# A change to a kernel

A Trainium2 kernel in raw Bass. Each change is traced through the code before it is run; then its result is given, and at the end why.

## The inputs

From the reference program:

~~~python
kernel_name = 'mk_adj_ffn_d1_adj_r2_e5c3f9'
_drawn_inputs = setup_inputs
def setup_inputs(seed: int=0):
    np.random.seed(seed)
    _w = jnp.asarray
    def _rec_inputs():
        import jax
        import jax.numpy as jnp
        _gk = jax.random.key(seed)
        x = -0.0002928 + 1 * jax.random.normal(jax.random.fold_in(_gk, 1), (2048, 512), jnp.float32)
        _w = (1.0 + jnp.arange(2048, dtype=jnp.float32)) ** (-0.5)
        _w = _w / _w.mean()
        _pij = jnp.clip(0.0078125 * _w[:, None] * _w[None, :], 0.0, 1.0)
        _a = jax.random.uniform(jax.random.fold_in(_gk, 2), (2048, 2048)) < _pij
        _af = _a.astype(jnp.float32)
        adj = _af
        return (x, adj)
    x, adj = _rec_inputs()
    def _L0_gnn_setup():
        import jax, jax.numpy as jnp
        import numpy as np
        N = 2048
        D_IN = 512
        H = 16
        DH = D_IN // H
        ALPHA = 0.2
        MASK_VAL = -65500.0
        key = jax.random.key(seed)
        ks = jax.random.split(key, 7)
        x = jax.random.normal(ks[0], (N, D_IN), dtype=jnp.float32)
        adj = jax.random.randint(ks[1], (N, N), 0, 2).astype(jnp.float32)
        s = 1.0 / np.sqrt(D_IN)
        W_seq = jax.random.normal(ks[2], (D_IN, D_IN), dtype=jnp.float32) * s
        a1 = jax.random.normal(ks[3], (DH,), dtype=jnp.float32) / np.sqrt(DH)
        a2 = jax.random.normal(ks[4], (DH,), dtype=jnp.float32) / np.sqrt(DH)
        W_out = jax.random.normal(ks[5], (D_IN, D_IN), dtype=jnp.float32) * s
        b_out = jax.random.normal(ks[6], (D_IN,), dtype=jnp.float32) * 0.01
        return {'x': x, 'adj': adj, 'W_seq': W_seq, 'a1': a1, 'a2': a2, 'W_out': W_out, 'b_out': b_out}
    _L0_gnn_all = _L0_gnn_setup()
    _L0_gnn_in = {k: v for k, v in _L0_gnn_all.items() if k in ('W_seq', 'a1', 'a2', 'W_out', 'b_out')}
    del _L0_gnn_all
    def _L0_ffn_setup():
        import jax, jax.numpy as jnp
        import numpy as np
        NUM_EXPERTS = 8
        CAPACITY_FACTOR = 1.0
        key = jax.random.key(seed)
        k1, k2, k3, k4 = jax.random.split(key, 4)
        B, S, D, E, F = (8, 1024, 512, NUM_EXPERTS, 2048)
        x = jax.random.normal(k1, (B, S, D), dtype=jnp.float32)
        router_w = jax.random.normal(k2, (D, E), dtype=jnp.float32) * D ** (-0.5)
        w1 = jax.random.normal(k3, (E, D, F), dtype=jnp.float32) * D ** (-0.5)
        w2 = jax.random.normal(k4, (E, F, D), dtype=jnp.float32) * F ** (-0.5)
        return {'x': x, 'router_w': router_w, 'w1': w1, 'w2': w2}
    _L0_ffn_all = _L0_ffn_setup()
    _L0_ffn_in = {k: v for k, v in _L0_ffn_all.items() if k in ('router_w', 'w1', 'w2')}
    del _L0_ffn_all
    return {'x': x, 'adj': adj, 'L0_gnn_W_seq': _L0_gnn_in['W_seq'], 'L0_gnn_a1': _L0_gnn_in['a1'], 'L0_gnn_a2': _L0_gnn_in['a2'], 'L0_gnn_W_out': _L0_gnn_in['W_out'], 'L0_gnn_b_out': _L0_gnn_in['b_out'], 'L0_ffn_router_w': _L0_ffn_in['router_w'], 'L0_ffn_w1': _L0_ffn_in['w1'], 'L0_ffn_w2': _L0_ffn_in['w2']}
def setup_inputs(seed=0):
    import zlib
    import numpy as np
    out = dict(_drawn_inputs(seed))
    spreads = {}
    factors = {'L0_gnn_b_out': 4.136}
    for name, (base, spread) in spreads.items():
        noise = np.random.default_rng([zlib.crc32(name.encode()), seed]).standard_normal(out[name].shape)
        drawn = base * np.exp(spread * noise) if base else spread * noise
        out[name] = jnp.asarray(drawn.astype(out[name].dtype))
    for name, factor in factors.items():
        out[name] = (out[name] * factor).astype(out[name].dtype)
    return out
~~~

## The kernel

This version passes the check below. Parts that the changes do not touch are left out, as marked.

~~~python
from contextlib import ExitStack
import concourse.bass as bass
from concourse import mybir
ALU = mybir.AluOpType
ACT = mybir.ActivationFunctionType
AX = mybir.AxisListType
F32 = mybir.dt.float32
BF16 = mybir.dt.bfloat16
F16 = mybir.dt.float16
I32 = mybir.dt.int32
U8 = mybir.dt.uint8
F8 = mybir.dt.float8e4
U32 = mybir.dt.uint32
F32R = mybir.dt.float32r
P = 128
EPS = 1e-5
# ... lines 17 to 21 left out
OFF = 4096
# ... lines 23 to 31 left out
    def done(self, ins):
        ins.then_inc(self.sem, 1)
        self.n += 1
        self.eng.wait_ge(self.sem, self.base + self.n)
def in_pairs(eng, tiles, first, last, body, steps=None, per=0, by=2):
    for t in range(first):
        body(t, t % by)
    loops = (tiles - first) // by
    if steps:
        start, steps.n, before = steps.base, 0, steps.n
        start = start + before
    with eng.Fori(0, loops) as i:
        for k in range(by):
            if steps:
                steps.base, steps.n = start + i * (by * per) + k * per, 0
            body(i * by + (first + k), k)
            assert not steps or steps.n == per, (steps.n, per)
    if steps:
        steps.base, steps.n = start + loops * by * per, 0
    for t in range(tiles, last):
        body(t, t % by)
def gnn_moe(nc, x, adj, W_seq, a1, a2, W_out, b_out, router_w, w1, w2, out):
    N, D = x.shape
    DH = a1.shape[0]
    H = D // DH
    E, _, F = w1.shape
    C = N // E
    T = N // P
    DK = D // P
    FT = F // P
    CT = C // P
    GP = FT // 2
    WC = 4
    FC = FT // WC
    DC = DH + 1
    VC = 2 * DC
# ... lines 68 to 73 stand in the diff
    s1T_dram = nc.dram_tensor("s1T_dram", (H, N), F32, kind="Internal").ap()
    slots_dram = nc.dram_tensor("slots_dram", (E * C, ROW), F32, kind="Internal").ap()
    with ExitStack() as ctx:
        def sem(name):
            return ctx.enter_context(nc.semaphore(name))
        CONST = 14336
        SIZE = 212608
        arena = ctx.enter_context(nc.sbuf_tensor("arena", [P, SIZE // 4], F32))
        cursor = [0]
        start_of = {}
        def at(offset, name, shape, dt):
            size = {F32: 4, F32R: 4, I32: 4, U32: 4, BF16: 2, F16: 2, U8: 1, F8: 1}[dt]
            n = size
            for s in shape[1:]:
                n *= s
            start_of[name] = offset
            cursor[0] = offset + (n + 31) // 32 * 32
            assert cursor[0] <= SIZE, (name, cursor[0])
            return nc.alloc_sbuf_tensor_at(name, shape, dt, offset=ARENA + offset)
        def after(name, shape, dt):
            return at(cursor[0], name, shape, dt)
# ... lines 95 to 98 left out
        ones_b = after("ones_b", [P, P], BF16)
        earlier_b = after("earlier_b", [P, P], BF16)
        a_bc = after("a_bc", [P, 2, DH], F32)
# ... lines 102 to 114 left out
        tile_stats = after("tile_stats", [P, T, 6], F32)
        rstd = after("rstd", [P, T], F32)
        newton = [after(f"newton{k}", [P, T], F32) for k in range(2)]
        deg = after("deg", [P, 2], F32)
        lonely = after("lonely", [P, 2], F32)
        router_sb = after("router_sb", [P, DK, E], F32)
        rden = after("rden", [P, 2, H], F32)
        logits = after("logits", [P, T, E], F32)
        rank8 = after("rank8", [P, E], F32)
        first8 = after("first8", [P, E], F32)
        rank8_i = after("rank8_i", [P, E], I32)
        first8_i = after("first8_i", [P, E], I32)
        slot_i = after("slot_i", [P, T], U32)
# ... lines 128 to 130 left out
        MAIN = cursor[0]
# ... lines 132 to 134 left out
        hid = after("hid", [P, T, H, DC], F32)
# ... lines 136 to 150 left out
        wseq_sb = at(start_of["a_row0"], "wseq_sb", [P, DK, D], F32)
        w_score = after("w_score", [P, DK, 2 * H], F32)
        assert cursor[0] <= start_of["mask0"]
        x_in = [at(start_of["mask0"] + k * D * 4, f"x_in{k}", [P, D], F32) for k in range(XB)]
        HC = D // 2
        wcat_hi = at(start_of["above0"], "wcat_hi", [P, DK, 2, HC + H], F32R)
        wcat_lo = after("wcat_lo", [P, DK, 2, HC + H], F32R)
        xnT_hi = [after(f"xnT_hi{k}", [P, DK, P], F32R) for k in range(2)]
        xnT_lo = [after(f"xnT_lo{k}", [P, DK, P], F32R) for k in range(2)]
        assert cursor[0] <= start_of["hid"]
        s1T = at(start_of["mask0"], "s1T", [H, N], F32)
        assert cursor[0] + 6 * H * T * 4 <= SIZE
        sumB = [after(f"sumB{k}", [P, H, T], F32) for k in range(6)]
        rows = at(MAIN, "rows", [P, T, ROW], F32)
        heads = [after(f"heads{k}", [P, D], F32) for k in range(2)]
        headsT = [after(f"headsT{k}", [P, DK, P], F32) for k in range(2)]
# ... lines 167 to 173 stand in the diff
            return raw, after(f"{name}_hi", shape, F32R), lo
        W_BASE = SIZE - 2 * WC * 2 * FC * D * 4
        w2_raw, w2_hi, w2_lo = zip(*(parts(W_BASE + c * 2 * FC * D * 4, f"w2_{c}", [P, FC, D]) for c in range(WC)))
        w1_raw, w1_hi, w1_lo = zip(*(parts(W_BASE + (WC + c) * 2 * FC * D * 4, f"w1_{c}", [P, DK, F // WC]) for c in range(WC)))
        xT_hi = [at(CONST, "xT_hi0", [P, DK, C], F32R), after("xT_hi1", [P, DK, C], F32R)]
        xT_lo = [after(f"xT_lo{k}", [P, DK, C], F32R) for k in range(2)]
        h_raw, h_hi, h_lo = parts(cursor[0], "h", [P, FT, C])
        slot_rows = [after("slot_rows0", [P, ROW], F32)]
        slot_rows += [after(f"slot_rows{k}", [P, ROW], F32) for k in range(1, 2 * CT)]
        slot_xn = [after(f"slot_xn{k}", [P, D], F32) for k in range(CT)]
# ... lines 184 to 193 stand in the diff
        consts = sem("consts")
        wseq_in, a_in, slot_init_out = sem("wseq_in"), sem("a_in"), sem("slot_init_out")
        x_loaded = [sem(f"x_loaded{k}") for k in range(XB)]
        adj_loaded = [sem(f"adj_loaded{k}") for k in range(2)]
# ... lines 198 to 201 left out
        wseq_hi_ready, wseq_ready, w_score_ready = sem("wseq_hi_ready"), sem("wseq_ready"), sem("w_score_ready")
# ... lines 203 to 207 left out
        var_ready, dev_ready = sem("var_ready"), sem("dev_ready")
# ... lines 209 to 216 left out
        heads_ready, heads_turned, headsT_ready = sem("heads_ready"), sem("heads_turned"), sem("headsT_ready")
        proj_product, z_ready, ez_ready = sem("proj_product"), sem("z_ready"), sem("ez_ready")
        mean_ready, row_ready = sem("mean_ready"), sem("row_ready")
        xn2_ready, xn2_turned, xn2T_ready = sem("xn2_ready"), sem("xn2_turned"), sem("xn2T_ready")
        logit_product, logits_ready, x1_out = sem("logit_product"), sem("logits_ready"), sem("x1_out")
        top_gap, top_exp, onehot_ready = sem("top_gap"), sem("top_exp"), sem("onehot_ready")
        counts_ready, slots_ready, scattered = sem("counts_ready"), sem("slots_ready"), sem("scattered")
# ... lines 224 to 232 left out
        def wait_apart(eng, sem, count):
            wait(eng, sem, count)
            if not isinstance(count, int):
                eng.sem_inc(waited, 1)
        def times_a(eng, i):
            half = slice(i // 2 * (D // 2), (i // 2 + 1) * (D // 2))
            for d in range(DK):
                ins = eng.tensor_tensor(w_times_a[:, i, d, :].rearrange("p (h c) -> p h c", c=DH),
# ... lines 241 to 259 stand in the diff
                         slot_init[:].unsqueeze(1).broadcast_to([P, T, ROW])).then_inc(slot_init_out, 16)
            sp.wait_ge(s1T_ready, 4)
            sp.dma_start(s1T_dram, s1T[:]).then_inc(s1T_out, 16)
            sp.wait_ge(s1T_out, 16)
            sp.wait_ge(slot_init_out, 16)
            sp.wait_ge(seq_ready, T)
            def load_a(h, k):
                wait(sp, mask_ready, (h - 1) * T)
                sp.dma_start(a_row[k][:], s1T_dram[bass.ds(h, 1), :].broadcast_to([P, N])).then_inc(a_row_in[k], 16)
            in_pairs(sp, H, 2, H, load_a)
            sp.dma_start(wout_sb[:], W_out.rearrange("(k p) n -> p k n", p=P)).then_inc(post_in, 16)
            sp.dma_start(bout_bc[:], b_out.rearrange("(o d) -> o d", o=1).broadcast_to([P, D])).then_inc(post_in, 16)
            sp.wait_ge(head_summed, 2 * H)
# ... lines 273 to 321 left out
        def _(pool):
# ... lines 323 to 327 left out
            pool.affine_select(out=ident[:], in_=ident[:], compare_op=ALU.not_equal, fill=1.0, base=0,
                               pattern=[[-1, P]], channel_multiplier=1).then_inc(consts, 1)
            pool.memset(slot_init[:].bitcast(I32)[:, D + 1:D + 2], OFF).then_inc(consts, 1)
            pool.wait_ge(consts, 3)
            pool.tensor_copy(ident_b[:], ident[:]).then_inc(consts, 1)
            pool.affine_select(out=earlier_b[:], in_=ones_b[:], compare_op=ALU.is_gt, fill=0.0, base=0,
                               pattern=[[1, P]], channel_multiplier=-1).then_inc(consts, 1)
            pool.iota(first8_i[:], pattern=[[-1, E]], base=E, channel_multiplier=0).then_inc(consts, 1)
            pool.iota(rank8_i[:], pattern=[[C, E]], base=0, channel_multiplier=0).then_inc(consts, 1)
            pool.wait_ge(wseq_in, 16)
            pool.wait_ge(a_in, 48)
            for i in range(2, 4):
                times_a(pool, i).then_inc(wa_products, 1)
# ... lines 341 to 349 stand in the diff
            for e in range(E):
                for c in range(CT):
                    n = e * CT + c
                    pool.wait_ge(y_ready, n + 1)
                    pool.indirect_dma_start(out, bass.IndirectOffsetOnAxis(slot_rows[n % (2 * CT)][:].bitcast(U32)[:, D + 1:D + 2], 0),
                                            y[c][:], None, bounds_check=N - 1, oob_is_err=False).then_inc(y_out[c], 16)
            for c in range(CT):
# ... lines 357 to 364 stand in the diff
                    wait(act, adj_turned1, t - 1)
                    act.wait_ge(adj_loaded[k], (t // 2 + 1) * 16 if isinstance(t, int) else (t - k) * 8 + 16)
                    act.activation(adj_b[k][:], adj_in[k][:], ACT.Copy, accum_out=deg[:, k:k + 1]).then_inc(deg_ready, 1)
# ... lines 368 to 373 stand in the diff
                    act.activation(xnT_hi[q][:].rearrange("p a b -> p (a b)"), ps[:, q, :], ACT.Copy).then_inc(xnT_hi_ready, 1)
                    act.wait_ge(adj_turned0, t)
                    act.activation(adjT[:, 0:T // 2, bass.ds((t - 1) * P, P)],
                                   ps[:, 4, :].bitcast(BF16).rearrange("p (j i) -> p j i", i=P), ACT.Copy).then_inc(adjT_half0, 1)
                if live(t, 3, T):
                    act.wait_ge(seq_product, t - 2)
                    act.activation(seq[:, bass.ds(t - 3, 1), :].rearrange("p o (g c) -> p (o g) c", g=2), ps[:, 2 + 4 * q:4 + 4 * q, 0:HC], ACT.Copy)
                    act.activation(scores[:, bass.ds(t - 3, 1), :].rearrange("p o (g h) -> p (o g) h", g=2),
                                   ps[:, 2 + 4 * q:4 + 4 * q, HC:HC + H], ACT.Copy).then_inc(seq_ready, 1)
            in_pairs(act, T, XB, T + 3, prepare, by=XB)
            act.wait_ge(var_ready, 1)
            act.activation(newton[1][:], newton[0][:], ACT.Sqrt).then_inc(dev_ready, 1)
# ... lines 386 to 416 left out
            def post(t, k):
                q = 1 - k
                if live(t, 0, T):
                    act.wait_ge(heads_turned, t + 1)
                    wait(act, proj_product, t - 1)
                    act.activation(headsT[k][:].rearrange("p a b -> p (a b)"), ps[:, k, :], ACT.Copy).then_inc(headsT_ready, 1)
                if live(t, 5, T):
                    act.wait_ge(xn2_turned, t - 4)
                    wait(act, logit_product, t - 6)
                    act.activation(xn2T[q][:].rearrange("p a b -> p (a b)"), ps[:, 4 + q, :], ACT.Copy).then_inc(xn2T_ready, 1)
                if live(t, 3, T):
                    act.wait_ge(z_ready, t - 2)
                    wait(act, row_ready, t - 4)
                    act.activation(ez[q][:], z[q][:], ACT.Exp).then_inc(ez_ready, 1)
                if live(t, 4, T):
                    act.wait_ge(mean_ready, t - 3)
# ... lines 433 to 443 stand in the diff
                    act.activation(xT_hi[k][:, :, c * P:(c + 1) * P],
                                   ps[:, 6 + c, :].rearrange("p (a b) -> p a b", b=P), ACT.Copy).then_inc(xT_hi_ready, 1)
            def first_part(hi, raw, loaded, e):
                act.wait_ge(loaded, e * 16 + 16)
                act.activation(hi[:], raw[:], ACT.Copy).then_inc(w_hi_ready, 1)
            def expert(e, k, more):
                for g in range(GP):
                    act.wait_ge(h_product, e * GP + g + 1)
                    for dst in (h_raw, h_hi):
                        ins = act.activation(dst[:, 2 * g:2 * g + 2, :].rearrange("p a b -> p (a b)"), ps[:, g % 4, :], ACT.Gelu_apprx_tanh)
                    ins.then_inc(h_hi_ready, 1)
# ... lines 455 to 465 left out
            with act.Fori(1, E // 2 - 1) as i:
                expert(i * 2, 0, True)
                expert(i * 2 + 1, 1, True)
            expert(E - 2, 0, True)
            expert(E - 1, 1, False)
        @block.vector
        def _(dve):
            steps = Steps(dve, dve_step)
            def copy(dst, src):
                return dve.tensor_scalar(dst, src, 1.0, None, ALU.mult)
# ... lines 476 to 515 stand in the diff
                if live(t, 1, T):
                    dve.wait_ge(xnT_hi_ready, t)
                    wait(dve, seq_product, t - 2)
                    dve.tensor_tensor(xnT_lo[q][:].rearrange("p a b -> p (a b)"), ps[:, q, :],
                                      xnT_hi[q][:].rearrange("p a b -> p (a b)").bitcast(F32), ALU.subtract).then_inc(xnT_ready, 1)
# ... lines 521 to 526 stand in the diff
                        ins = sum_w_times_a(i)
                    steps.done(ins)
                    ws = w_score[:].rearrange("p k (g h) -> p k g h", g=2)
# ... lines 530 to 536 stand in the diff
            dve.wait_ge(bmax_turned, 1)
            steps.done(dve.tensor_reduce(bmaxT[:], ps[0:H, 4, 0:P], AX.X, ALU.max))
            dve.tensor_scalar(bdiag[:], ident[0:H, 0:H], bmaxT[:, 0:1], None, ALU.mult).then_inc(bdiag_ready, 1)
            dve.wait_ge(bmax_spread, 1)
            steps.done(dve.tensor_copy(B_bc[:], ps[:, 5, 0:H]))
            B_all = B_bc[:].unsqueeze(2).broadcast_to([P, H, T])
            s1 = scores[:, :, 0:H].rearrange("p t h -> p h t")
            s2 = scores[:, :, H:2 * H].rearrange("p t h -> p h t")
            dve.tensor_tensor(sumB[0][:], s2, B_all, ALU.subtract).then_inc(args_ready, 1)
            steps.done(dve.tensor_tensor(sumB[1][:], s1, B_all, ALU.add))
# ... lines 547 to 570 left out
            def combine(h):
                for half in range(2):
                    s = slice(half * T // 2, (half + 1) * T // 2)
                    dve.wait_ge(lo_ready, h * 2 + half + 1)
                    ins = dve.tensor_tensor(both[:, s, :], node_ps[:, s, 0:VC], both[:, s, :], ALU.add).then_inc(sums_free, 1)
# ... lines 576 to 637 left out
            def post(t, k):
# ... lines 639 to 642 left out
                if live(t, 0, T):
                    hd = hid[:, bass.ds(t, 1), :, :].rearrange("p o h c -> p (o h) c")
                    steps.done(dve.reciprocal(rden[:, k, :], hd[:, :, DH]))
                    wait(dve, heads_turned, t - 1)
                    dve.tensor_tensor(heads[k][:].rearrange("p (h c) -> p h c", c=DH), hd[:, :, 0:DH],
                                      rden[:, k, :].unsqueeze(2).broadcast_to([P, H, DH]), ALU.mult).then_inc(heads_ready, 1)
                if live(t, 3, T):
                    dve.wait_ge(proj_product, t - 2)
                    dve.tensor_tensor(z[q][:], ps[:, 2 + q, :], bout_bc[:], ALU.add).then_inc(z_ready, 1)
                if live(t, 4, T):
                    if isinstance(t, int) and t == 4:
                        dve.wait_ge(rows_in, 16 * ROW_LOADS)
                    row = rows[:, bass.ds(t - 4, 1), 0:D].rearrange("p o d -> p (o d)")
                    dve.wait_ge(ez_ready, t - 3)
                    steps.done(dve.tensor_scalar(ez[k][:], ez[k][:], 1.0, -1.0, ALU.min, ALU.add))
# ... lines 658 to 703 stand in the diff
                    wait(dve, sx_turned, (e - 1) * CT + c + 1)
                    r = slot_rows[CT * k + c]
                    dve.tensor_scalar(slot_xn[c][:], r[:, 0:D], r[:, D + 2:D + 3], r[:, D + 3:D + 4], ALU.subtract, ALU.mult).then_inc(sx_ready, 1)
            def second_part(lo, raw, hi, count):
                dve.wait_ge(w_hi_ready, count)
                dve.tensor_tensor(lo[:], raw[:], hi[:].bitcast(F32), ALU.subtract).then_inc(w_ready, 1)
            def turn_slots(e, k):
                for c in range(CT):
                    s = slice(c * P, (c + 1) * P)
                    dve.wait_ge(xT_hi_ready, e * CT + c + 1)
                    dve.tensor_tensor(xT_lo[k][:, :, s], ps[:, 6 + c, :].rearrange("p (a b) -> p a b", b=P),
                                      xT_hi[k][:, :, s].bitcast(F32), ALU.subtract).then_inc(xT_ready, 1)
            def expert(e, k, more):
# ... lines 717 to 728 left out
                for c in range(CT):
# ... lines 730 to 732 left out
                    dve.scalar_tensor_tensor(out=y[c][:], in0=ps[:, 4 + c, :], scalar=r[:, D:D + 1], in1=r[:, 0:D],
                                             op0=ALU.mult, op1=ALU.add).then_inc(y_ready, 1)
            for c in range(WC):
# ... lines 736 to 740 left out
            with dve.Fori(1, E // 2 - 1) as i:
                expert(i * 2, 0, True)
                expert(i * 2 + 1, 1, True)
            expert(E - 2, 0, True)
            expert(E - 1, 1, False)
# ... lines 746 to 752 stand in the diff
                ins.then_inc(ready, 1)
            def product(dst, a_hi, a_lo, b_hi, b_lo, first, last):
                for n, (a, b) in enumerate(((a_hi, b_hi), (a_hi, b_lo), (a_lo, b_hi))):
                    ins = pe.matmul(dst, a, b, start=first and n == 0, stop=last and n == 2, skip_group_check=True)
                return ins
            def prepare(t, k):
                q = 1 - k
                if live(t, 1, T):
# ... lines 761 to 764 left out
                    for half, (left, turned) in enumerate(((adjT_half0, adj_turned0), (adjT_half1, adj_turned1))):
                        wait(pe, left, t - 1)
                        bank = ps[:, 4 + half, :].bitcast(BF16)
                        for j in range(T // 2):
                            jt = half * (T // 2) + j
                            ins = pe.transpose(bank[:, j * P:(j + 1) * P], adj_b[q][:, jt * P:(jt + 1) * P], ident_b[:])
                        ins.then_inc(turned, 1)
                if live(t, 2, T):
# ... lines 773 to 778 left out
                    for g in range(2):
                        for d in range(DK):
                            ins = product(ps[:, 2 + 4 * k + g, 0:HC + H], xnT_hi[k][:, d, :], xnT_lo[k][:, d, :],
# ... lines 782 to 789 left out
            for g in range(4):
                for t in range(4 * g, 4 * g + 4):
                    ins = pe.transpose(ps[0:H, g, (t % 4) * P:(t % 4 + 1) * P], scores[:, t, 0:H], ident[:])
# ... lines 793 to 798 left out
            with pe.Fori(0, H // 2) as i:
                for k in range(2):
# ... lines 801 to 803 left out
                    for half, j in ((b, a + c) for a in range(0, T, 2) for b in range(2) for c in range(2)):
# ... lines 805 to 808 left out
                        for n in range(half * T // 2, (half + 1) * T // 2):
                            cols = slice(n * P, (n + 1) * P)
                            ins = pe.matmul(node_ps[:, n, 0:2 * VC], masks[j % NM][:, cols].bitcast(F8), tb[:, j, 0:2 * VC],
# ... lines 812 to 814 left out
                            ins = pe.matmul(node_ps[:, n, 0:2 * VC].rearrange("p (b c) -> p b c", b=2)[:, :, DC:VC],
# ... lines 816 to 821 left out
            def post(t, k):
                q = 1 - k
                if live(t, 2, T):
                    pe.wait_ge(headsT_ready, t - 1)
                    wait(pe, z_ready, t - 3)
                    for d in range(DK):
                        ins = pe.matmul(ps[:, 2 + k, :], headsT[k][:, d, :], wout_sb[:, d, :], start=(d == 0), stop=(d == DK - 1))
                    ins.then_inc(proj_product, 1)
                if live(t, 6, T):
                    pe.wait_ge(xn2T_ready, t - 5)
                    wait(pe, logits_ready, t - 7)
                    for d in range(DK):
                        ins = pe.matmul(ps[:, 6 + k, 0:E], xn2T[k][:, d, :], router_sb[:, d, :], start=(d == 0), stop=(d == DK - 1))
                    ins.then_inc(logit_product, 1)
                if live(t, 0, T):
                    pe.wait_ge(heads_ready, t + 1)
                    wait(pe, headsT_ready, t - 1)
                    turn(k, heads[k], heads_turned)
                if live(t, 5, T):
# ... lines 841 to 851 stand in the diff
                    wait(pe, xT_ready, (e - 1) * CT + c + 1)
                    turn(6 + c, slot_xn[c], sx_turned)
            def expert(e, k, more):
                pe.wait_ge(xT_ready, e * CT + CT)
                for g in range(GP):
                    c = g * WC // GP
                    if g % (GP // WC) == 0:
                        pe.wait_ge(w_ready, e * 2 * WC + c + 1)
                    wait(pe, h_ready, e * GP + g - 3)
                    for f in range(2 * g, 2 * g + 2):
                        cols = slice((f - c * FC) * P, (f - c * FC + 1) * P)
                        for d in range(DK):
                            ins = product(ps[:, g % 4, (f % 2) * C:(f % 2 + 1) * C], w1_hi[c][:, d, cols], w1_lo[c][:, d, cols],
# ... lines 865 to 868 left out
                for f in range(FT):
                    w = f // FC
                    if f % FC == 0:
                        pe.wait_ge(w_ready, e * 2 * WC + WC + w + 1)
                    if f % 2 == 0:
                        pe.wait_ge(h_ready, e * GP + f // 2 + 1)
                    for c in range(CT):
                        if f == 0:
                            wait(pe, y_ready, (e - 1) * CT + c + 1)
                        s = slice(c * P, (c + 1) * P)
                        ins = product(ps[:, 4 + c, :], h_hi[:, f, s], h_lo[:, f, s], w2_hi[w][:, f % FC, :], w2_lo[w][:, f % FC, :],
                                      f == 0, f == FT - 1)
                        if f == FT - 1:
# ... lines 882 to 888 stand in the diff
            with pe.Fori(1, E // 2 - 1) as i:
                expert(i * 2, 0, True)
                expert(i * 2 + 1, 1, True)
            expert(E - 2, 0, True)
            expert(E - 1, 1, False)
# ... lines 894 to 910 left out
~~~

## The check

Each version is built for the chip and then run in the instruction-level simulator with its race detector on. The run must end, and the outputs must be finite and agree with the reference within bounds. A version can fail by a data race, a semaphore race, a deadlock, NaN or inf, wrong values, a read of memory that it has not written, or a refusal by the build. The simulator fills memory that was never written with NaN and refuses most reads of bytes that still belong to an earlier tile.

## Change 1, to the kernel above

~~~diff
--- before.py
+++ after.py
@@ -68,6 +68,7 @@
     ROW = D + 4
     ACT_TILES = [j for j in range(T) if j not in DVE_TILES]
     ROW_LOADS = 4
+    RG = 2
     XB = 4
     NT, NM = 11, 8
     assert len(ACT_TILES) % NT == 0 and T % NM == 0
@@ -167,7 +168,10 @@
         z = [after(f"z{k}", [P, D], F32) for k in range(2)]
         xn2 = [after(f"xn2_{k}", [P, D], F32) for k in range(2)]
         xn2T = [after(f"xn2T{k}", [P, DK, P], F32) for k in range(2)]
-        assert cursor[0] <= start_of["hid"], (cursor[0], start_of["hid"])
+        gap, gap_exp, is_top, one_hot, expert_start = (after(f"rt{k}", [P, T, E], F32) for k in range(5))
+        top, first, gap_sum, slot_base, ahead, dropped = (after(f"rt1_{k}", [P, T], F32) for k in range(6))
+        oh_b = after("oh_b", [P, T, E], BF16)
+        assert cursor[0] <= SIZE - 2 * WC * 2 * FC * D * 4, cursor[0]
         def parts(offset, name, shape):
             raw = at(offset, f"{name}_raw", shape, F32)
             lo = at(offset, f"{name}_lo", shape, F32R)
@@ -184,10 +188,6 @@
         y = [after(f"y{k}", [P, D], F32) for k in range(CT)]
         assert cursor[0] <= W_BASE, (cursor[0], W_BASE)
         ez = [at(start_of["scores"], "ez0", [P, D], F32), at(start_of["uu"], "ez1", [P, D], F32)]
-        rt = [at(start_of["heads0"] + 512 * k, f"rt{k}", [P, T, E], F32) for k in range(8)]
-        rt1 = [at(start_of["heads0"] + 4096 + 64 * k, f"rt1_{k}", [P, T], F32) for k in range(6)]
-        cum_b = at(start_of["heads0"] + 4608, "cum_b", [P, T, E], BF16)
-        oh_b = at(start_of["heads0"] + 4864, "oh_b", [P, T, E], BF16)
         ps = ctx.enter_context(nc.psum_tensor("ps", [P, 8, 512], F32))
         node_ps = ps[:, :, :].rearrange("p b (i c) -> p (b i) c", i=2)
         pool_step, dve_step = sem("pool_step"), sem("dve_step")
@@ -241,19 +241,23 @@
                                         wseq_sb[:, d, half].rearrange("p (h c) -> p h c", c=DH),
                                         a_bc[:, i % 2, :].unsqueeze(1).broadcast_to([P, H // 2, DH]), ALU.mult)
             return ins
+        def group(g):
+            return slice(g * (T // RG), (g + 1) * (T // RG))
+        SPREAD, ROUTE_0 = T + 3, T + 4
         block = ctx.enter_context(nc.Block())
         @block.sync
         def _(sp):
-            sp.dma_start(wseq_sb[:], W_seq.rearrange("(k p) n -> p k n", p=P)).then_inc(wseq_in, 16)
-            for i, a in enumerate((a1, a2)):
-                sp.dma_start(a_bc[:, i, :], a.rearrange("(o d) -> o d", o=1).broadcast_to([P, DH])).then_inc(a_in, 16)
-            sp.dma_start(router_sb[:], router_w.rearrange("(k p) e -> p k e", p=P)).then_inc(a_in, 16)
             def load(t, m):
                 k = m % 2
                 wait(sp, xn_ready, t - XB + 1)
                 sp.dma_start(x_in[m][:], x[bass.ds(t * P, P), :]).then_inc(x_loaded[m], 16)
                 wait(sp, deg_ready, t - 1)
                 sp.dma_start(adj_in[k][:], adj[bass.ds(t * P, P), :]).then_inc(adj_loaded[k], 16)
+                if isinstance(t, int) and t == 0:
+                    sp.dma_start(wseq_sb[:], W_seq.rearrange("(k p) n -> p k n", p=P)).then_inc(wseq_in, 16)
+                    for i, a in enumerate((a1, a2)):
+                        sp.dma_start(a_bc[:, i, :], a.rearrange("(o d) -> o d", o=1).broadcast_to([P, DH])).then_inc(a_in, 16)
+                    sp.dma_start(router_sb[:], router_w.rearrange("(k p) e -> p k e", p=P)).then_inc(a_in, 16)
             in_pairs(sp, T, XB, T, load, by=XB)
             sp.wait_ge(consts, 8)
             sp.dma_start(slots_dram.rearrange("(n p) r -> p n r", p=P),
@@ -341,9 +345,10 @@
             pool.wait_ge(rows_in, 16 * ROW_LOADS)
             pool.iota(rows[:].bitcast(I32)[:, :, D + 1], pattern=[[P, T]], base=0, channel_multiplier=1).then_inc(token_number, 1)
             pool.wait_ge(token_number, 1)
-            pool.wait_ge(slots_ready, 1)
-            pool.wait_ge(row_ready, T)
             for t in range(T):
+                if t % (T // RG) == 0:
+                    pool.wait_ge(slots_ready, t // (T // RG) + 1)
+                    pool.wait_ge(row_ready, t + T // RG)
                 pool.indirect_dma_start(slots_dram, bass.IndirectOffsetOnAxis(slot_i[:, t:t + 1], 0), rows[:, t, :], None,
                                         bounds_check=E * C - 1, oob_is_err=False).then_inc(scattered, 16)
             pool.wait_ge(x1_out, 16 * T)
@@ -357,8 +362,6 @@
                 pool.wait_ge(y_out[c], 16 * E)
         @block.scalar
         def _(act):
-            act.wait_ge(wseq_in, 16)
-            act.activation(wcat_hi[:, :, :, 0:HC], wseq_sb[:].rearrange("p k (g c) -> p k g c", c=HC), ACT.Copy).then_inc(wseq_hi_ready, 1)
             def prepare(t, m):
                 k, q = m % 2, 1 - m % 2
                 if live(t, 0, T):
@@ -368,6 +371,9 @@
                     act.wait_ge(centered, t + 1)
                     wait(act, xn_turned, t - 1)
                     act.activation(xn[k][:], x_in[m][:], ACT.Identity, bias=mean[:, k:k + 1]).then_inc(xn_ready, 1)
+                if isinstance(t, int) and t == 0:
+                    act.wait_ge(wseq_in, 16)
+                    act.activation(wcat_hi[:, :, :, 0:HC], wseq_sb[:].rearrange("p k (g c) -> p k g c", c=HC), ACT.Copy).then_inc(wseq_hi_ready, 1)
                 if live(t, 1, T):
                     act.wait_ge(xn_turned, t)
                     wait(act, seq_product, t - 2)
@@ -433,11 +439,16 @@
                     wait(act, xn2_turned, t - 5)
                     act.activation(xn2[k][:], ez[k][:], ACT.Identity, bias=mean[:, k:k + 1]).then_inc(xn2_ready, 1)
                     act.activation(rows[:, bass.ds(t - 4, 1), 0:D].rearrange("p o d -> p (o d)"), ez[k][:], ACT.Copy).then_inc(row_ready, 1)
+                if isinstance(t, int) and t == SPREAD:
+                    act.wait_ge(var_ready, 2)
+                    act.activation(newton[1][:], newton[0][:], ACT.Sqrt).then_inc(dev_ready, 1)
+                if isinstance(t, int) and t == ROUTE_0:
+                    gap_exps(0)
+            def gap_exps(g):
+                act.wait_ge(top_gap, g + 1)
+                act.activation(gap_exp[:, group(g), :], gap[:, group(g), :], ACT.Exp).then_inc(top_exp, 1)
             in_pairs(act, T, 8, T + 7, post)
-            act.wait_ge(var_ready, 2)
-            act.activation(newton[1][:], newton[0][:], ACT.Sqrt).then_inc(dev_ready, 1)
-            act.wait_ge(top_gap, 1)
-            act.activation(rt[1][:], rt[0][:], ACT.Exp).then_inc(top_exp, 1)
+            gap_exps(1)
             def turn_slots(e, k):
                 for c in range(CT):
                     act.wait_ge(sx_turned, e * CT + c + 1)
@@ -476,40 +487,31 @@
             def negative_mean(src, k, t, used, count, ready):
                 st = stats[:, k, :]
                 steps.done(dve.bn_stats(st, src))
+                copy(tile_stats[:, bass.ds(t, 1), :].rearrange("p o c -> p (o c)"), st)
                 wait(dve, used, count)
                 dve.tensor_scalar(mean[:, k:k + 1], st[:, 1:2], st[:, 4:5], -0.5, ALU.add, ALU.mult).then_inc(ready, 1)
-                copy(tile_stats[:, bass.ds(t, 1), :].rearrange("p o c -> p (o c)"), st)
-            def inverse_deviation(st, nth):
-                a, b = newton[0], newton[1]
-                steps.done(dve.tensor_tensor(a[:], st[:, :, 2], st[:, :, 5], ALU.add))
-                steps.done(dve.tensor_scalar(a[:], a[:], 1.0 / D, EPS, ALU.mult, ALU.add))
-                steps.done(dve.tensor_tensor(b[:], st[:, :, 1], st[:, :, 4], ALU.subtract))
-                steps.done(dve.tensor_tensor(b[:], b[:], b[:], ALU.mult))
-                dve.scalar_tensor_tensor(out=a[:], in0=b[:], scalar=0.25, in1=a[:], op0=ALU.mult, op1=ALU.add).then_inc(var_ready, 1)
+            def inverse_deviation(nth):
+                st, a, b, r = tile_stats, newton[0][:], newton[1][:], rstd[:]
+                steps.done(dve.tensor_tensor(a, st[:, :, 2], st[:, :, 5], ALU.add))
+                steps.done(dve.tensor_scalar(a, a, 1.0 / D, EPS, ALU.mult, ALU.add))
+                steps.done(dve.tensor_tensor(b, st[:, :, 1], st[:, :, 4], ALU.subtract))
+                steps.done(dve.tensor_tensor(b, b, b, ALU.mult))
+                dve.scalar_tensor_tensor(out=a, in0=b, scalar=0.25, in1=a, op0=ALU.mult, op1=ALU.add).then_inc(var_ready, 1)
                 dve.wait_ge(dev_ready, nth)
-                steps.done(dve.reciprocal(rstd[:], newton[1][:]))
-                steps.done(dve.tensor_tensor(newton[1][:], rstd[:], rstd[:], ALU.mult))
-                steps.done(dve.scalar_tensor_tensor(out=newton[1][:], in0=newton[1][:], scalar=-0.5, in1=newton[0][:], op0=ALU.mult, op1=ALU.mult))
-                steps.done(dve.scalar_tensor_tensor(out=rstd[:], in0=newton[1][:], scalar=1.5, in1=rstd[:], op0=ALU.add, op1=ALU.mult))
+                steps.done(dve.reciprocal(r, b))
+                steps.done(dve.tensor_tensor(b, r, r, ALU.mult))
+                steps.done(dve.scalar_tensor_tensor(out=b, in0=b, scalar=-0.5, in1=a, op0=ALU.mult, op1=ALU.mult))
+                steps.done(dve.scalar_tensor_tensor(out=r, in0=b, scalar=1.5, in1=r, op0=ALU.add, op1=ALU.mult))
             def sum_w_times_a(i):
                 for d in range(DK):
                     ins = dve.tensor_reduce(w_score[:, d, (i % 2) * H + (i // 2) * (H // 2):(i % 2) * H + (i // 2 + 1) * (H // 2)],
                                             w_times_a[:, i, d, :].rearrange("p (h c) -> p h c", c=DH), AX.X, ALU.add)
                 return ins
-            dve.wait_ge(wseq_in, 16)
-            dve.wait_ge(a_in, 48)
-            for i in range(2):
-                steps.done(times_a(dve, i))
-                sum_w_times_a(i)
             def prepare(t, m):
                 k, q = m % 2, 1 - m % 2
                 if live(t, 0, T):
                     dve.wait_ge(x_loaded[m], (t // XB + 1) * 16 if isinstance(t, int) else (t - m) * (16 // XB) + 16)
                     negative_mean(x_in[m][:], k, t, xn_ready, t - 1, centered)
-                    if isinstance(t, int) and t == 0:
-                        dve.wait_ge(wseq_hi_ready, 1)
-                        dve.tensor_tensor(wcat_lo[:, :, :, 0:HC], wseq_sb[:].rearrange("p k (g c) -> p k g c", c=HC),
-                                          wcat_hi[:, :, :, 0:HC].bitcast(F32), ALU.subtract).then_inc(wseq_ready, 1)
                     dve.wait_ge(deg_ready, t + 1)
                     steps.done(dve.tensor_scalar(lonely[:, k:k + 1], deg[:, k:k + 1], 0.0, None, ALU.is_equal))
                     dve.tensor_scalar(adj_b[k][:], adj_b[k][:], lonely[:, k:k + 1], EDGE, ALU.add, ALU.mult).then_inc(adjb_ready, 1)
@@ -521,6 +523,15 @@
                     dve.wait_ge(adj_turned1, t)
                     copy(adjT[:, T // 2:T, bass.ds((t - 1) * P, P)],
                          ps[:, 5, :].bitcast(BF16).rearrange("p (j i) -> p j i", i=P)).then_inc(adjT_half1, 1)
+                if isinstance(t, int) and t == 0:
+                    dve.wait_ge(wseq_in, 16)
+                    dve.wait_ge(a_in, 48)
+                    for i in range(2):
+                        steps.done(times_a(dve, i))
+                        sum_w_times_a(i)
+                    dve.wait_ge(wseq_hi_ready, 1)
+                    dve.tensor_tensor(wcat_lo[:, :, :, 0:HC], wseq_sb[:].rearrange("p k (g c) -> p k g c", c=HC),
+                                      wcat_hi[:, :, :, 0:HC].bitcast(F32), ALU.subtract).then_inc(wseq_ready, 1)
                 if isinstance(t, int) and t == 1:
                     for i in range(2, 4):
                         dve.wait_ge(wa_products, i - 1)
@@ -530,7 +541,7 @@
                     steps.done(copy(wcat_hi[:, :, :, HC:HC + H], ws))
                     dve.tensor_tensor(wcat_lo[:, :, :, HC:HC + H], ws, wcat_hi[:, :, :, HC:HC + H].bitcast(F32), ALU.subtract).then_inc(w_score_ready, 1)
             in_pairs(dve, T, XB, T + 3, prepare, steps, 2, by=XB)
-            inverse_deviation(tile_stats, 1)
+            inverse_deviation(1)
             dve.wait_ge(seq_ready, T)
             steps.done(dve.tensor_tensor(scores[:], scores[:], rstd[:].unsqueeze(2).broadcast_to([P, T, 2 * H]), ALU.mult))
             dve.tensor_reduce(bmax[:], scores[:, :, H:2 * H].rearrange("p t h -> p h t"), AX.X, ALU.max).then_inc(bmax_ready, 1)
@@ -658,46 +669,45 @@
                     steps.done(dve.scalar_tensor_tensor(out=ez[k][:], in0=z[k][:], scalar=0.0, in1=ez[k][:], op0=ALU.max, op1=ALU.add))
                     steps.done(dve.tensor_tensor(ez[k][:], row, ez[k][:], ALU.add))
                     negative_mean(ez[k][:], k, t - 4, xn2_ready, t - 5, mean_ready)
-            in_pairs(dve, T, 8, T + 7, post, steps, 5)
-            dve.wait_ge(logits_ready, T)
-            dve.wait_ge(heads_turned, T)
-            dve.wait_ge(consts, 8)
-            inverse_deviation(tile_stats, 2)
-            steps.done(dve.tensor_tensor(newton[0][:], tile_stats[:, :, 1], tile_stats[:, :, 4], ALU.add))
-            dve.tensor_scalar(rows[:, :, D + 2], newton[0][:], 0.5, None, ALU.mult)
-            dve.tensor_copy(rows[:, :, D + 3], rstd[:])
-            steps.done(dve.tensor_tensor(logits[:], logits[:], rstd[:].unsqueeze(2).broadcast_to([P, T, E]), ALU.mult))
-            top = rt1[0]
-            steps.done(dve.tensor_reduce(top[:], logits[:], AX.X, ALU.max))
-            top_all = top[:].unsqueeze(2).broadcast_to([P, T, E])
-            dve.tensor_tensor(rt[0][:], logits[:], top_all, ALU.subtract).then_inc(top_gap, 1)
+                if isinstance(t, int) and t == SPREAD:
+                    dve.wait_ge(mean_ready, T)
+                    inverse_deviation(2)
+                    steps.done(dve.tensor_tensor(newton[0][:], tile_stats[:, :, 1], tile_stats[:, :, 4], ALU.add))
+                    dve.tensor_scalar(rows[:, :, D + 2], newton[0][:], 0.5, None, ALU.mult)
+                    steps.done(dve.tensor_copy(rows[:, :, D + 3], rstd[:]))
+                if isinstance(t, int) and t == ROUTE_0:
+                    route(0)
+            def route(g):
+                s, n = group(g), T // RG
+                def each(a):
+                    return a.unsqueeze(2).broadcast_to([P, n, E])
+                def experts(a):
+                    return a.unsqueeze(1).broadcast_to([P, n, E])
+                dve.wait_ge(logits_ready, n * (g + 1))
+                steps.done(dve.tensor_reduce(top[:, s], logits[:, s, :], AX.X, ALU.max))
+                steps.done(dve.tensor_tensor(is_top[:, s, :], logits[:, s, :], each(top[:, s]), ALU.is_equal))
+                dve.tensor_tensor(gap[:, s, :], logits[:, s, :], each(top[:, s]), ALU.subtract)
+                steps.done(dve.tensor_tensor(is_top[:, s, :], is_top[:, s, :], experts(first8[:]), ALU.mult))
+                steps.done(dve.tensor_reduce(first[:, s], is_top[:, s, :], AX.X, ALU.max))
+                steps.done(dve.tensor_tensor(one_hot[:, s, :], is_top[:, s, :], each(first[:, s]), ALU.is_equal))
+                dve.tensor_copy(oh_b[:, s, :], one_hot[:, s, :]).then_inc(onehot_ready, 1)
+                dve.tensor_tensor(gap[:, s, :], gap[:, s, :], each(rstd[:, s]), ALU.mult).then_inc(top_gap, 1)
+                steps.done(dve.tensor_tensor(expert_start[:, s, :], one_hot[:, s, :], experts(rank8[:]), ALU.mult))
+                dve.tensor_reduce(slot_base[:, s], expert_start[:, s, :], AX.X, ALU.add)
+                dve.wait_ge(counts_ready, g + 1)
+                steps.done(dve.tensor_tensor(is_top[:, s, :], ps[:, 0, g * n * E:(g + 1) * n * E].rearrange("p (t e) -> p t e", e=E),
+                                             one_hot[:, s, :], ALU.mult))
+                steps.done(dve.tensor_reduce(ahead[:, s], is_top[:, s, :], AX.X, ALU.add))
+                dve.tensor_tensor(slot_base[:, s], slot_base[:, s], ahead[:, s], ALU.add)
+                steps.done(dve.tensor_scalar(dropped[:, s], ahead[:, s], float(C), float(OFF), ALU.is_ge, ALU.mult))
+                dve.tensor_tensor(slot_i[:, s], slot_base[:, s], dropped[:, s], ALU.add)
+                dve.wait_ge(top_exp, g + 1)
+                steps.done(dve.tensor_reduce(gap_sum[:, s], gap_exp[:, s, :], AX.X, ALU.add))
+                dve.reciprocal(rows[:, s, D], gap_sum[:, s]).then_inc(slots_ready, 1)
             dve.tensor_copy(first8[:], first8_i[:])
             dve.tensor_copy(rank8[:], rank8_i[:])
-            steps.done(dve.tensor_tensor(rt[2][:], logits[:], top_all, ALU.is_equal))
-            steps.done(dve.tensor_tensor(rt[2][:], rt[2][:], first8[:].unsqueeze(1).broadcast_to([P, T, E]), ALU.mult))
-            steps.done(dve.tensor_reduce(rt1[1][:], rt[2][:], AX.X, ALU.max))
-            steps.done(dve.tensor_tensor(rt[3][:], rt[2][:], rt1[1][:].unsqueeze(2).broadcast_to([P, T, E]), ALU.is_equal))
-            steps.done(dve.tensor_copy(oh_b[:], rt[3][:]))
-            steps.done(dve.memset(rt[4][:], 0.0))
-            steps.done(dve.tensor_copy(rt[4][:, 1:T, :], rt[3][:, 0:T - 1, :]))
-            a, b, d = rt[4], rt[5], 1
-            while d < T:
-                dve.tensor_copy(b[:, 0:d, :], a[:, 0:d, :])
-                steps.done(dve.tensor_tensor(b[:, d:T, :], a[:, d:T, :], a[:, 0:T - d, :], ALU.add))
-                a, b, d = b, a, 2 * d
-            dve.tensor_copy(cum_b[:], a[:]).then_inc(onehot_ready, 1)
-            dve.wait_ge(top_exp, 1)
-            steps.done(dve.tensor_reduce(rt1[2][:], rt[1][:], AX.X, ALU.add))
-            dve.reciprocal(rows[:, :, D], rt1[2][:])
-            steps.done(dve.tensor_tensor(rt[6][:], rt[3][:], rank8[:].unsqueeze(1).broadcast_to([P, T, E]), ALU.mult))
-            steps.done(dve.tensor_reduce(rt1[3][:], rt[6][:], AX.X, ALU.add))
-            dve.wait_ge(counts_ready, 1)
-            steps.done(dve.tensor_tensor(rt[7][:], ps[:, 0, 0:T * E].rearrange("p (t e) -> p t e", e=E), rt[3][:], ALU.mult))
-            steps.done(dve.tensor_reduce(rt1[4][:], rt[7][:], AX.X, ALU.add))
-            steps.done(dve.tensor_scalar(rt1[5][:], rt1[4][:], float(C), float(OFF), ALU.is_ge, ALU.mult))
-            steps.done(dve.tensor_tensor(rt1[4][:], rt1[4][:], rt1[5][:], ALU.add))
-            steps.done(dve.tensor_tensor(rt1[4][:], rt1[4][:], rt1[3][:], ALU.add))
-            dve.tensor_copy(slot_i[:], rt1[4][:]).then_inc(slots_ready, 1)
+            in_pairs(dve, T, 8, T + 7, post, steps, 5)
+            route(1)
             def norm_slots(e, k):
                 dve.wait_ge(slot_in[k], (e // 2 + 1) * 16 * CT if isinstance(e, int) else (e - k) * 8 * CT + 16 * CT)
                 for c in range(CT):
@@ -746,7 +756,6 @@
         @block.tensor
         def _(pe):
             pe.wait_ge(consts, 8)
-            pe.wait_ge(wseq_in, 16)
             def turn(dst_bank, src, ready):
                 for d in range(DK):
                     ins = pe.transpose(ps[:, dst_bank, d * P:(d + 1) * P], src[:, d * P:(d + 1) * P], ident[:])
@@ -841,11 +850,20 @@
                     pe.wait_ge(xn2_ready, t - 4)
                     wait(pe, xn2T_ready, t - 6)
                     turn(4 + q, xn2[q], xn2_turned)
+                if isinstance(t, int) and t == ROUTE_0:
+                    count(0)
+            def count(g):
+                n = T // RG
+                counts = ps[:, 0, g * n * E:(g + 1) * n * E].rearrange("p (t e) -> p t e", e=E)
+                pe.wait_ge(onehot_ready, g + 1)
+                ins = pe.matmul(counts, earlier_b[:], oh_b[:, group(g), :], start=True, stop=False, skip_group_check=True)
+                for t in range((g + 1) * n - 1):
+                    behind = max(t + 1 - g * n, 0)
+                    ins = pe.matmul(counts[:, behind:n, :], ones_b[:], oh_b[:, t:t + 1, :].broadcast_to([P, n - behind, E]),
+                                    start=False, stop=(t == (g + 1) * n - 2), skip_group_check=True)
+                ins.then_inc(counts_ready, 1)
             in_pairs(pe, T, 8, T + 7, post)
-            pe.wait_ge(onehot_ready, 1)
-            counts = ps[:, 0, 0:T * E]
-            pe.matmul(counts, earlier_b[:], oh_b[:].rearrange("p t e -> p (t e)"), start=True, stop=False)
-            pe.matmul(counts, ones_b[:], cum_b[:].rearrange("p t e -> p (t e)"), start=False, stop=True).then_inc(counts_ready, 1)
+            count(1)
             def turn_slots(e):
                 for c in range(CT):
                     pe.wait_ge(sx_ready, e * CT + c + 1)
@@ -882,7 +900,7 @@
                             ins.then_inc(y_product, 1)
                     if f % FC == FC - 1 and f < FT - 1:
                         ins.then_inc(w2_used, 1)
-            pe.wait_ge(slots_ready, 1)
+            pe.wait_ge(slots_ready, RG)
             turn_slots(0)
             expert(0, 0, True)
             expert(1, 1, True)
~~~

### Trace

1. Hunks, in order.
- `RG = 2`: two routing groups.
- New `gap … expert_start` ([P,T,E] F32), `top … dropped` ([P,T] F32) and `oh_b`, placed behind `xn2T`. The assert now compares with the weight base instead of `hid`.
- `rt`, `rt1`, `cum_b` and the old `oh_b` over `heads0` go.
- `group`, `SPREAD = T+3 = 19`, `ROUTE_0 = T+4 = 20`.
- SP: weight DMAs move behind the first x and adj loads.
- Pool: scatter waits on `slots_ready` and `row_ready` per group.
- ACT: `wcat_hi` moves into `prepare(0)`. The second Sqrt and first gap Exp move into `post`.
- DVE: `tile_stats` copy moves before `mean`. Weight work moves to the end of `prepare(0)`. The deviation moves to t=19 and `route(0)` to t=20. `route(1)` follows.
- PE: loses its `wseq_in` wait. `count(g)` in bank 0 replaces two matmuls. `slots_ready` is waited to RG.

2. Sizes: N=2048, D=512, T=16, E=8, C=256, H=16, F=2048, FC=4. From MAIN, `rows` is 16·516·4 = 33024, then `heads`, `headsT`, `z`, `xn2`, `xn2T` at 4096 each: 53504. The new buffers add 5·512 + 6·64 + 256 = 3200, ending at MAIN+56704. The weight base is 212608−131072 = 81536, so MAIN may be up to 24832. The lines just before `MAIN = cursor[0]` are left out and `CONST` is 14336; the new assert checks the bound.

3. Do the new buffers hit something live? The old assert, passed, says MAIN+53504 <= `hid`. `hid` is 16·16·33·4 = 33792 bytes, so the extra 3200 bytes can reach at most into `hid`, never to `scores` or `uu` if these lie beyond it. Printed `post` reads `hid` only on DVE under `live(t, 0, T)`, last at t=15; the first write is in `route(0)` at t=20 on the same engine, behind many `steps.done`. Weight DMAs land at 81536 and up, excluded by the new assert.

4. Do the slot buffers of the expert phase overlap them? They may: `y`, placed after `slot_rows` and `slot_xn`, reaches into that range. The gathers need complete scatters, and these wait `slots_ready` 2, carried by the last DVE instruction of `route(1)`. Before it DVE has waited `counts_ready` 2 (PE finished with `oh_b`) and `top_exp` 2 (ACT finished with `gap`). No reader is left.

5. Start-up. SP at t=0 issues x, adj, then the weights, all without a positive wait. `load(2)` waits `deg_ready` 1, from ACT t=0, which needs only adj. ACT: `adj_b`, `centered` 1, `xn`, then `wseq_in`, `wcat_hi`. DVE: stats, `mean`, `deg_ready` 1, `adj_b`, then `wseq_in`, `a_in` 48, `times_a`, `wseq_hi_ready`, `wcat_lo`. No cycle: ACT reaches `wcat_hi` after waiting only for `centered`, which DVE gives first. Pool still waits `wseq_in` and `a_in` itself.

6. PE's removed `wseq_in`: it never reads `wseq_sb` in printed lines. `wcat` is produced behind `wseq_ready` and `w_score_ready`; PE's waits on them would be in left-out lines 773 to 778. The transposes of t=1 need only `ident`, covered by `consts` 8. The place of `w_times_a` is also left out.

7. Steps accounting. `negative_mean` still has one `steps.done`, so `prepare` keeps 2 per trip; `post` changes only under `isinstance(t, int)`. The prologue's extra steps enter `before`; those at t=19 and 20 come after the loop's base is reset to an int. The asserted counts 2 and 5 hold.

8. `tile_stats` at t=19: the copy of tile 15 has no increment, but the next DVE instruction, `mean`, increments `mean_ready` to 16, and `dve.wait_ge(mean_ready, T)` stands before the read. The VectorE queue is strict FIFO per the Trainium skill's PSUM page, and the VectorE page's warning that DRAIN does not make a read-after-write safe is met by that semaphore.

9. Removed DVE waits: `logits_ready` T becomes n(g+1); `heads_turned` T guarded the `heads0` overlay, gone now; `consts` 8 guarded `first8_i`. Is that last one still covered? PE waits `consts` 8, later raises `bmax_turned`, and DVE waits `bmax_turned` 1 before the copies. Closed transitively. Many `steps.done` separate the copies from `route(0)`.

10. Deadlock at t=19..21. DVE 19: `mean_ready` 16, `var_ready` 2, waits `dev_ready` 2. ACT 19 needs `mean_ready` 16 and `xn2_turned` 15 (PE 19, needing `xn2_ready` 15 from ACT 18), then gives `dev_ready`. PE 20: `xn2T_ready` 15 (ACT 19), `logits_ready` 13, `xn2_ready` 16, turn, then `onehot_ready` 1. DVE 20: `logits_ready` 8, raises `onehot_ready` and `top_gap` before waiting `counts_ready` 1. ACT 20: `xn2_turned` 16, given by PE before `count(0)`; then `top_gap` 1. DVE then gets `top_exp` 1. The logits copy itself is in lines 639 to 642, ahead of the route call; if it trails PE by one trip, tile 13 is copied at t=20 and PE 21's wait for 14 is met. The chain runs out.

11. `count(g)` values. g=0: `earlier_b` on tiles 0..7 with start, columns 0..63; t=0..6 add tile t to tiles t+1..7. g=1: columns 64..127; t=0..7 have `behind` 0, t=8 gives 1, t=14 gives 7, one tile left; stop at t=14. Every tile receives exactly all earlier tiles. All operands are bf16, the step-0 broadcast is a moving read, and the sums are exact in fp32.

12. Bits: does start in g=1 harm g=0? It clears the whole bank's bits, not its data. Group 0 is complete, and DVE read it before `onehot_ready` 2. Bank 0's last other use is the `headsT` turn of tile 14, copied by ACT; PE waited `headsT_ready` 16 at t=17. Remaining `post` work uses banks 4 to 7, so no engine meets another in bank 0.

13. `route` arithmetic. `is_top` on unscaled logits picks the same maximum since `rstd` is positive. Times `first8` (8..1) and max gives the first expert. `gap` is subtracted, then multiplied by `rstd` after an intervening done. `slot_base` is reduced without done, but the done on the counts product follows before its next read. `slot_base += ahead` is likewise followed by `done(dropped)`. `slot_i` takes whole numbers up to about 8K in fp32, written to U32. A dropped row is at least 4096, above bound 2047.

14. Pool group 0 reads `rows[:, 0:8, :]`: columns 0:D by `row_ready` 8, D+1 by Pool itself, D+2 and D+3 from t=19, column D and `slot_i` through `slots_ready` 1, an increment on the last instruction. DVE's later writes touch tiles 8..15 only. At group 1, t=8 waits `slots_ready` 2 and `row_ready` 16. PE's expert phase waits 2 before reusing bank 0.

15. Names: `gap_exps`, `route` and `count` are defined before their `in_pairs` calls, and t=19, 20 lie in range(16, 23). `newton` and `rstd` have no other printed reader at t=19.

16. Nothing failing is found. The riskiest new access is the accumulating read of `counts` per group in the shared bank 0, closed by `dve.wait_ge(counts_ready, g + 1)` and PE's `onehot_ready, g + 1`. The residual doubt is in left-out waits and the place of `w_times_a`. The forecast is a pass.

Verdict before the run: it passes the check (chance of passing: 86 in 100).

### Result

The version passed the check.

## Why change 1 passed

A near version failed with a data race:

~~~text
RaceCondition: Single-core race (core 0)
READ(tile_stats_68) without proper synchronization with prior op WRITE(tile_stats_68) which is DVE instruction #846, but this READ is only synchronized with DVE instructions through #844.
Prior Instruction I-2949 : DVE TensorScalarPtr out=[dt.float32@tile_stats_68_set+90:[[96, 128], [1, 6]]] in=[dt.float32@stats_66_set+6:[[12, 128], [1, 6]], 1] op0=AluOpType.mult reverse0=False op1=AluOpType.bypass reverse1=False apply_transpose=False is_tensor_scalar_addr=False is_scalar_tensor_tensor=False is_tensor_tensor_scan=False negate_second_output=False 
[cut]
~~~

From that version to this one (the hunks that bear on the fault; 9 others are left out):

~~~diff
--- before.py
+++ after.py
@@ -244,12 +244,8 @@
         def group(g):
             return slice(g * (T // RG), (g + 1) * (T // RG))
-        ROUTE_0, SPREAD_1 = T, T + 3
+        SPREAD, ROUTE_0 = T + 3, T + 4
         block = ctx.enter_context(nc.Block())
         @block.sync
         def _(sp):
-            sp.dma_start(wseq_sb[:], W_seq.rearrange("(k p) n -> p k n", p=P)).then_inc(wseq_in, 16)
-            for i, a in enumerate((a1, a2)):
-                sp.dma_start(a_bc[:, i, :], a.rearrange("(o d) -> o d", o=1).broadcast_to([P, DH])).then_inc(a_in, 16)
-            sp.dma_start(router_sb[:], router_w.rearrange("(k p) e -> p k e", p=P)).then_inc(a_in, 16)
             def load(t, m):
                 k = m % 2
@@ -490,9 +488,9 @@
                 st = stats[:, k, :]
                 steps.done(dve.bn_stats(st, src))
+                copy(tile_stats[:, bass.ds(t, 1), :].rearrange("p o c -> p (o c)"), st)
                 wait(dve, used, count)
                 dve.tensor_scalar(mean[:, k:k + 1], st[:, 1:2], st[:, 4:5], -0.5, ALU.add, ALU.mult).then_inc(ready, 1)
-                copy(tile_stats[:, bass.ds(t, 1), :].rearrange("p o c -> p (o c)"), st)
-            def inverse_deviation(s, nth):
-                st, a, b, r = tile_stats[:, s, :], newton[0][:, s], newton[1][:, s], rstd[:, s]
+            def inverse_deviation(nth):
+                st, a, b, r = tile_stats, newton[0][:], newton[1][:], rstd[:]
                 steps.done(dve.tensor_tensor(a, st[:, :, 2], st[:, :, 5], ALU.add))
                 steps.done(dve.tensor_scalar(a, a, 1.0 / D, EPS, ALU.mult, ALU.add))
@@ -672,15 +670,12 @@
                     steps.done(dve.tensor_tensor(ez[k][:], row, ez[k][:], ALU.add))
                     negative_mean(ez[k][:], k, t - 4, xn2_ready, t - 5, mean_ready)
-                if isinstance(t, int) and t == SPREAD_1:
-                    spread(1)
+                if isinstance(t, int) and t == SPREAD:
+                    dve.wait_ge(mean_ready, T)
+                    inverse_deviation(2)
+                    steps.done(dve.tensor_tensor(newton[0][:], tile_stats[:, :, 1], tile_stats[:, :, 4], ALU.add))
+                    dve.tensor_scalar(rows[:, :, D + 2], newton[0][:], 0.5, None, ALU.mult)
+                    steps.done(dve.tensor_copy(rows[:, :, D + 3], rstd[:]))
                 if isinstance(t, int) and t == ROUTE_0:
-                    spread(0)
                     route(0)
-            def spread(g):
-                s = group(g)
-                inverse_deviation(s, 2 + g)
-                steps.done(dve.tensor_tensor(newton[0][:, s], tile_stats[:, s, 1], tile_stats[:, s, 4], ALU.add))
-                dve.tensor_scalar(rows[:, s, D + 2], newton[0][:, s], 0.5, None, ALU.mult)
-                steps.done(dve.tensor_copy(rows[:, s, D + 3], rstd[:, s]))
             def route(g):
                 s, n = group(g), T // RG
~~~

The weak point is the `tile_stats` copy of the last tile. At t=19 DVE handles tile 15 and then at once reads all of `tile_stats`, while that `copy(...)` carries no increment of its own.

Here the copy stands before the `mean` instruction, which ends in `.then_inc(ready, 1)`. `dve.wait_ge(mean_ready, T)` then waits for the 16th such increment before `inverse_deviation(2)`. The PSUM page calls the VectorE queue strict FIFO, and the checker accepted the later instruction's completion as covering the copy.

The near version put the copy after `mean`, and `spread(1)` at T+3 had no wait before its first read of `tile_stats`. Its message names the write at `tile_stats_68_set+90`, six values wide. 90 = 15·6, so it is tile 15. The write is DVE #846, with the reader synchronized only through #844. The message is cut before the reader's line; it is likely the first `tensor_tensor` of `inverse_deviation`, which reads `st[:, :, 2]` and `st[:, :, 5]`.

The rule comes from the message and from the VectorE page: program order and DRAIN do not make a same-engine read-after-write safe. In the kernel before the change, the last copy was followed by further waits, among them `dve.wait_ge(logits_ready, T)`, before the second read.

The trace in hindsight. The forecast was right. Step 8 decided it: it found the copy without an increment, the later `mean` increment and the wait for 16. Step 16 ranked the bank 0 counts as riskiest instead; the near run shows the tile 15 read was the narrow place.

One false step: step 5, "after waiting only for `centered`". ACT also waits for `adj_loaded` 16 and `wseq_in` 16 there, both fed by DMAs that SP issues freely at t=0, so no cycle follows. A second is in step 6, "The transposes of t=1 need only `ident`": the adjacency transposes read `ident_b`, and all of them also read their data tiles. `ident_b` is covered too, since its `tensor_copy` raises `consts` and PE waits for 8, so the conclusion about the constants stands.

Steps 2, 3, 6 and 10, among others, leaned on left-out lines: the value of MAIN, the place of `scores` and `uu`, PE's weight waits, and the logits copy. Step 6 also left the place of `w_times_a` open. The pass settles these for the checker, not for the chip.

To carry over. When a read of per-tile results moves to just after the last tile's write on the same VectorE queue, check that this write, or a later compute instruction on that queue, raises a semaphore that is waited to its final count before the read, or that an explicit drain stands between.
